# A change to a kernel

A Trainium2 kernel in raw Bass. Each change is traced through the code before it is run; then its result is given, and at the end why.

## The inputs

From the reference program:

~~~python
kernel_name = 'mk_hybrid_d1_jaxref_r8_04fd11'
~~~

The reference program's inputs, by name, type and shape:

~~~text
L0_attn_a_x: float32 [4, 1024, 128]
L0_attn_a_Wqkv: float32 [384, 128]
L0_attn_a_bqkv: float32 [384]
L0_attn_a_Wpre: float32 [16, 16]
L0_attn_a_Wpost: float32 [16, 16]
L0_attn_a_Wout: float32 [128, 128]
L0_attn_a_bout: float32 [128]
L0_attn_b_Wq: float32 [256, 128]
L0_attn_b_Wkv_down: float32 [64, 128]
L0_attn_b_Wk_up: float32 [256, 64]
L0_attn_b_Wv_up: float32 [256, 64]
L0_attn_b_Wo: float32 [128, 256]
L0_ffn_w_router: float32 [128]
L0_ffn_W_qkv: float32 [384, 128]
L0_ffn_W_out: float32 [128, 128]
L0_ffn_g1: float32 [128]
L0_ffn_g2: float32 [128]
L0_ffn_W1: float32 [341, 128]
L0_ffn_W2: float32 [341, 128]
L0_ffn_W3: float32 [128, 341]
~~~

## The kernel

This version passes the check below. Parts that the changes do not touch are left out, as marked.

~~~python
from contextlib import ExitStack
import numpy as np
import concourse.bass as bass
from concourse import mybir
ALU = mybir.AluOpType
ACT = mybir.ActivationFunctionType
AX = mybir.AxisListType
F32 = mybir.dt.float32
F16 = mybir.dt.float16
P = 128
NB, SEQ, D = 4, 1024, 128
TPB = SEQ // P
NT = NB * TPB
NTOK = NB * SEQ
CH = 512
NCH = NTOK // CH
HA, HDA = 16, 8
HB, HDB = 8, 32
RANK = 64
CAP = 64
DFF = 341
HALF = SEQ // 2
UNITS = 4
TILES = 4
JB = SEQ // P
TURN_T = UNITS * TILES
TURN_J = UNITS * JB
AHEAD_A = 10
AHEAD_B = 6
LAG = 3
FULL = (2, 4, 6)
SPLIT_RING, FULL_RING = 5, 3
# ... lines 33 to 38 stand in the diff
    eng.sem_inc(passed, 1)
class Store:
    def __init__(self, nc, stack):
        self.nc, self.stack, self.stage_sems = nc, stack, []
    def sem(self, name):
        self.stage_sems.append(self.nc.alloc_semaphore(name=name))
        return self.stage_sems[-1]
    def end_stage(self):
        self.nc.all_engine_barrier()
        self.nc.clear_and_free_semaphores(self.stage_sems)
        self.nc.all_engine_barrier()
        self.stage_sems = []
    def sb(self, stack, name, shape, dt=F32):
        return stack.enter_context(self.nc.sbuf_tensor(name, shape, dt))
    def ps(self, stack, name, shape, dt=F32):
        return stack.enter_context(self.nc.psum_tensor(name, shape, dt))
class LnWork:
    def __init__(self, st, stack, tag, xn):
        self.stats = st.sb(stack, tag + "_stats", [P, NT, 6])
        self.mv = st.sb(stack, tag + "_mv", [P, NT, 2])
        self.ve = st.sb(stack, tag + "_ve", [P, NT])
        self.sd = st.sb(stack, tag + "_sd", [P, NT])
        self.r0 = st.sb(stack, tag + "_r0", [P, NT])
        self.t0 = st.sb(stack, tag + "_t0", [P, NT])
        self.t1 = st.sb(stack, tag + "_t1", [P, NT])
        self.rstd = st.sb(stack, tag + "_rstd", [P, NT])
        self.xn = xn
        self.step = st.sem(tag + "_step")
        self.ve_ready = st.sem(tag + "_ve_ready")
        self.sd_ready = st.sem(tag + "_sd_ready")
        self.normed = st.sem(tag + "_normed")
def layernorm_vector(dve, w, x, wait_x):
    for t in range(NT):
        if t % TPB == 0:
            wait_x(t // TPB)
        last = dve.bn_stats(w.stats[:, t, :], x[:, t, :])
    last.then_inc(w.step, 1)
    dve.wait_ge(w.step, 1)
    for t in range(NT):
        last = dve.bn_aggr(w.mv[:, t, :], w.stats[:, t, :])
    last.then_inc(w.step, 1)
    dve.wait_ge(w.step, 2)
    dve.tensor_scalar(w.ve[:], w.mv[:, :, 1], LN_EPS, None, ALU.add).then_inc(w.ve_ready, 1)
# ... lines 82 to 85 left out
    for t in range(NT):
        dve.tensor_scalar(w.xn[:, t, :], x[:, t, :], w.mv[:, t, 0:1], w.rstd[:, t:t + 1],
                          ALU.subtract, ALU.mult).then_inc(w.normed, 1)
def newton_rsqrt(dve, step, n, v, r0, t0, t1, out):
    dve.wait_ge(step, n)
    dve.tensor_tensor(t0[:], r0[:], r0[:], ALU.mult).then_inc(step, 1)
    dve.wait_ge(step, n + 1)
    dve.tensor_tensor(t1[:], t0[:], v[:], ALU.mult).then_inc(step, 1)
    dve.wait_ge(step, n + 2)
    dve.tensor_scalar(t0[:], t1[:], -0.5, 1.5, ALU.mult, ALU.add).then_inc(step, 1)
    dve.wait_ge(step, n + 3)
    dve.tensor_tensor(out[:], r0[:], t0[:], ALU.mult).then_inc(step, 1)
# ... lines 98 to 100 left out
def prepare_a(st, io, x, qT, v, k_dram, wpre, wpost):
    nc = st.nc
    with ExitStack() as s:
        xn = st.sb(s, "a_xn", [P, NT, D])
        ln = LnWork(st, s, "lna", xn)
        ident = st.sb(s, "a_ident", [P, P])
# ... lines 107 to 110 left out
        rope = st.sb(s, "a_rope", [P, 4, SEQ])
        hT = st.sb(s, "a_hT", [P, NTOK])
        khi = st.sb(s, "a_khi", [P, NTOK], F16)
        klo = st.sb(s, "a_klo", [P, NTOK], F16)
        prod = st.sb(s, "a_prod", [P, 4, 2, CH])
        kT = st.sb(s, "a_kT", [P, 2, CH])
        tps = [st.ps(s, f"a_tps{i}", [P, CH]) for i in range(2)]
        qkps = [st.ps(s, f"a_qkps{i}", [P, CH]) for i in range(4)]
        vps = [st.ps(s, f"a_vps{i}", [P, CH]) for i in range(2)]
        x_in = [st.sem(f"a_x_in{b}") for b in range(NB)]
# ... lines 121 to 129 left out
        def _(sp):
            for b in range(NB):
                sp.dma_start(x[:, b * TPB:(b + 1) * TPB, :],
                             io["x"][b].rearrange("(t p) d -> p t d", p=P)).then_inc(x_in[b], 16)
            for b in range(NB):
                own = slice(b * SEQ, (b + 1) * SEQ)
                sp.wait_ge(klo_ready, 2 * b + 2)
                sp.dma_start(k_dram[0, :, own], khi[:, own]).then_inc(k_stored, 16)
                sp.dma_start(k_dram[1, :, own], klo[:, own]).then_inc(k_stored, 16)
            sp.wait_ge(k_stored, 32 * NB)
        @block.scalar
        def _(act):
            act.dma_start(ident[:], io["ident"]).then_inc(w_in, 16)
# ... lines 143 to 150 left out
            for c in range(NCH + 2):
                if c < NCH:
                    act.wait_ge(transposed, c + 1)
                    act.copy(hT[:, c * CH:(c + 1) * CH], tps[c % 2][:]).then_inc(hT_ready, 1)
                if 1 <= c <= NCH:
                    m = c - 1
                    act.wait_ge(v_done, m + 1)
                    act.copy(v[:, m * CH:(m + 1) * CH], vps[m % 2][:]).then_inc(v_kept, 1)
                if c >= 2:
                    m = c - 2
                    act.wait_ge(qk_summed, 2 * m + 2)
                    act.copy(khi[:, m * CH:(m + 1) * CH], kT[:, m % 2, :]).then_inc(khi_ready, 1)
        @block.tensor
        def _(pe):
            pe.wait_ge(w_in, 16 * LOADS)
            for c in range(NCH + 1):
                if c < NCH:
# ... lines 168 to 170 left out
                    for k in range(4):
                        last = pe.transpose(tps[c % 2][:, k * P:(k + 1) * P], ln.xn[:, 4 * c + k, :], ident[:])
                    last.then_inc(transposed, 1)
                if c >= 1:
# ... lines 175 to 178 left out
                    for k in range(4):
                        last = pe.matmul(vps[m % 2][:, k * D:(k + 1) * D],
                                         hT[:, m * CH + k * P:m * CH + (k + 1) * P], wv[:],
                                         start=(k == 0), stop=True, skip_group_check=True)
# ... lines 183 to 189 left out
        def _(dve):
            layernorm_vector(dve, ln, x, lambda b: dve.wait_ge(x_in[b], 16))
            dve.wait_ge(w_in, 16 * LOADS)
            for c in range(NCH):
                at = (c * CH) % SEQ
                for i in range(4):
# ... lines 196 to 198 left out
                    dve.scalar_tensor_tensor(out=prod[:, i, c % 2, :], in0=qkps[i][:], scalar=bqk[:, i:i + 1],
                                             in1=rope[:, i, at:at + CH], op0=ALU.add,
                                             op1=ALU.mult).then_inc(prod_ready, 1)
            for c in range(NCH):
                dve.wait_ge(v_kept, c + 1)
                vv = v[:, c * CH:(c + 1) * CH].rearrange("p (k d) -> p k d", k=4)
                dve.tensor_tensor(vv, vv, bv[:, None, :].broadcast_to([P, 4, D]), ALU.add)
        @block.gpsimd
        def _(pool):
            for c in range(NCH):
                pool.wait_ge(prod_ready, 4 * c + 2)
                pool.tensor_tensor(qT[:, c * CH:(c + 1) * CH], prod[:, 0, c % 2, :], prod[:, 1, c % 2, :],
                                   ALU.add).then_inc(qk_summed, 1)
# ... lines 212 to 214 left out
                pool.tensor_tensor(kT[:, c % 2, :], prod[:, 2, c % 2, :], prod[:, 3, c % 2, :],
                                   ALU.add).then_inc(qk_summed, 1)
                pool.wait_ge(khi_ready, c + 1)
                pool.wait_ge(qk_summed, 2 * c + 2)
                pool.tensor_tensor(klo[:, c * CH:(c + 1) * CH], kT[:, c % 2, :], khi[:, c * CH:(c + 1) * CH],
                                   ALU.subtract).then_inc(klo_ready, 1)
def attend_a(st, qT, v, k_dram, wpre, wpost, accT):
    nc = st.nc
    heads = NB * HA
    turns = heads // 2
    tpb = turns // NB
    with ExitStack() as s:
        probs = st.sb(s, "a_probs", [P, 4, SEQ])
        parts = st.sb(s, "a_parts", [P, 4, 2, SEQ], F16)
        pT = st.sb(s, "a_pT", [P, UNITS, 2, JB, HALF], F16)
# ... lines 230 to 233 left out
        kcur = st.sb(s, "a_kcur", [P, 2, SEQ], F16)
        qs = st.sb(s, "a_qs", [P, 2, 2, SEQ], F16)
        qtmp = st.sb(s, "a_qtmp", [P, SEQ])
        vs = st.sb(s, "a_vs", [P, 2, 2, JB, D], F16)
        vtmp = st.sb(s, "a_vtmp", [P, JB, D])
        score_ps = [st.ps(s, f"a_score_ps{i}", [P, SEQ]) for i in range(2)]
        out_ps = [st.ps(s, f"a_out_ps{i}", [P, HALF]) for i in range(2)]
# ... lines 241 to 259 left out
        def _(sp):
            def load_k(b):
                for part in range(2):
                    sp.dma_start(kcur[:, part, :], k_dram[part, :, bass.ds(b * SEQ, SEQ)]).then_inc(k_in, 16)
# ... lines 264 to 280 left out
            for b in range(NB):
# ... lines 282 to 284 left out
                for t in range(TURN_T):
                    if t == K_LOAD_AT and b + 1 < NB:
# ... lines 287 to 290 left out
        def _(pe):
            def scores(n, t):
# ... lines 293 to 297 left out
                cols = slice(half * HALF + k * P, half * HALF + (k + 1) * P)
# ... lines 299 to 304 left out
                for c in range(2):
                    kc = slice(c * CH, (c + 1) * CH)
                    pe.matmul(out[:, kc], q0, kcur[:, 0, kc], start=True, stop=False)
                    pe.matmul(out[:, kc], q0, kcur[:, 1, kc], start=False, stop=False)
                for c in range(2):
                    kc = slice(c * CH, (c + 1) * CH)
                    last = pe.matmul(out[:, kc], q1, kcur[:, 0, kc], start=False, stop=True)
                last.then_inc(scored, 1)
            def times_v(n, j):
                u, jb = j // JB, j % JB
                slot, half = u // 2, u % 2
                if jb == 0:
                    for k in range(TILES):
                        count = 16 * (UNITS * n + u + 1)
                        pe.wait_ge(hi_turned[k], count)
                        pe.wait_ge(lo_turned[k], count)
# ... lines 321 to 327 left out
                pe.matmul(out, vs[:, slot, 0, jb, :], hi, start=first, stop=False, skip_group_check=True)
                pe.matmul(out, vs[:, slot, 0, jb, :], lo, start=False, stop=False, skip_group_check=True)
                pe.matmul(out, vs[:, slot, 1, jb, :], hi, start=False, stop=final,
                          skip_group_check=True).then_inc(pv_done, 1)
# ... lines 332 to 344 left out
        def _(act):
            def exponentiate(n, t):
# ... lines 347 to 351 left out
                act.activation(probs[:, t % 4, :], score_ps[t % 2][:], ACT.Exp, bias=negmax[:, t:t + 1],
                               accum_out=den[:, t:t + 1]).then_inc(exp_done, 1)
                act.wait_ge(exp_done, T + 1)
                act.mul(dens[:, t:t + 1], den[:, t:t + 1], 1.0 / PSCALE).then_inc(dens_ready, 1)
            def scale_q(g):
                if not (isinstance(g, int) and g == 0):
                    wait_apart(act, act_passed, q_step, 2 * g)
                act.activation(qtmp[:], qT[:, bass.ds((g // HA) * SEQ, SEQ)], ACT.Copy,
# ... lines 360 to 376 left out
        def _(dve):
            def row_max(n, t):
                n, t = n + t // TURN_T, t % TURN_T
                dve.wait_ge(scored, TURN_T * n + t + 1)
                dve.tensor_reduce(negmax[:, t:t + 1], score_ps[t % 2][:], AX.X, ALU.max,
# ... lines 382 to 386 left out
            def low(n, t):
# ... lines 388 to 392 left out
                dve.scalar_tensor_tensor(out=parts[:, t % 4, 1, :], in0=probs[:, t % 4, :],
                                         scalar=rden[:, t:t + 1], in1=parts[:, t % 4, 0, :],
                                         op0=ALU.mult, op1=ALU.subtract).then_inc(lo_ready, 1)
            def keep(n, half):
                dve.wait_ge(pv_done, TURN_J * n + (3 + half) * JB)
                to = accT[:, bass.ds((n // tpb) * SEQ + half * HALF, HALF)]
                dve.tensor_tensor(to, out_ps[half][:], to, ALU.add).then_inc(out_kept, 1)
# ... lines 400 to 424 left out
        def _(pool):
            def q_part(g, slot, i, first=False):
                if i == 0:
# ... lines 428 to 430 left out
                    pool.tensor_scalar(qs[:, slot, 0, :], qtmp[:], 1.0, 1.0, ALU.mult,
                                       ALU.mult).then_inc(q_step, 1)
                else:
                    pool.wait_ge(q_step, 2 * g + 1)
                    pool.tensor_tensor(qs[:, slot, 1, :], qtmp[:], qs[:, slot, 0, :],
                                       ALU.subtract).then_inc(q_step, 1)
            def v_part(g, slot, i, first=False):
                b, h = g // HA, g % HA
                if i == 0:
                    src = v[:, bass.ds(b * SEQ, SEQ)].rearrange("p (j d) -> p j d", j=JB)
                    w = wpost[:, bass.ds(h * D, D)][:, None, :].broadcast_to([P, JB, D])
                    pool.tensor_tensor(vtmp[:], src, w, ALU.mult).then_inc(v_step, 1)
                elif i == 1:
# ... lines 444 to 446 left out
                    pool.tensor_scalar(vs[:, slot, 0, :, :], vtmp[:], 1.0, 1.0, ALU.mult,
                                       ALU.mult).then_inc(v_step, 1)
                else:
                    pool.wait_ge(v_step, 3 * g + 2)
                    pool.tensor_tensor(vs[:, slot, 1, :, :], vtmp[:], vs[:, slot, 0, :, :],
                                       ALU.subtract).then_inc(v_step, 1)
            def high(n, t):
# ... lines 454 to 456 left out
                pool.tensor_scalar(parts[:, t % 4, 0, :], probs[:, t % 4, :], rden[:, t:t + 1], 1.0,
                                   ALU.mult, ALU.mult).then_inc(hi_ready, 1)
# ... lines 459 to 475 left out
def attend_b(st, q_dram, k_dram, v_all, oT, ident):
    nc = st.nc
    heads = NB * HB
# ... lines 479 to 490 left out
    with ExitStack() as s:
        probs = st.sb(s, "b_probs", [P, TURN_T, SEQ])
        pT = st.sb(s, "b_pT", [P, SPLIT_RING, 2, HALF], F16)
# ... lines 494 to 497 left out
        qs = st.sb(s, "b_qs", [P, 2, SEQ], F16)
        ks = st.sb(s, "b_ks", [P, 2, SEQ], F16)
        vs = st.sb(s, "b_vs", [P, 2, JB, vw], F16)
        v32 = st.sb(s, "b_v32", [P, 2, JB, HDB])
        score_ps = [st.ps(s, f"b_score_ps{i}", [P, SEQ]) for i in range(2)]
        turn_ps = [st.ps(s, f"b_turn_ps{i}", [P, HALF]) for i in range(TURN_BANKS)]
        out_ps = st.ps(s, "b_out_ps", [P, HALF])
# ... lines 505 to 519 left out
        def _(sp):
            def load_head(g, slot):
                for part in range(4):
                    rows = slice(part * HDB, (part + 1) * HDB)
                    sp.dma_start(qs[rows, slot, :], q_dram[part // 2, bass.ds(g, 1)]
                                 .rearrange("o d t -> (o d) t")).then_inc(qk_in[slot], 16)
                    sp.dma_start(ks[rows, slot, :], k_dram[part % 2, bass.ds(g, 1)]
# ... lines 527 to 534 left out
        def _(pe):
            def scores(n, t):
# ... lines 537 to 541 left out
                cols = slice(half * HALF + k * P, half * HALF + (k + 1) * P)
                if t % 8 == 0:
                    pe.wait_ge(qk_in[slot], 128 * (n + 1))
                for c in range(2):
                    kc = slice(c * CH, (c + 1) * CH)
# ... lines 547 to 549 left out
            def turn(n, j):
                u, jb = j // JB, j % JB
                if jb == 0:
                    pe.wait_ge(normed, TURN_T * n + TILES * (u + 1))
                if not (isinstance(n, int) and n == 0 and j < TURN_BANKS):
                    wait_parts(pe, n, bank_before(j))
                for k in range(TILES):
                    last = pe.transpose(turn_ps[j % TURN_BANKS][:, k * P:(k + 1) * P],
                                        probs[:, TILES * u + k, jb * P:(jb + 1) * P], ident[:])
                last.then_inc(turned, 1)
# ... lines 560 to 565 left out
            def times_v(n, j):
# ... lines 567 to 576 left out
                if jb in FULL:
                    for i in range(2):
                        own = slice(i * HALF // 2, (i + 1) * HALF // 2)
                        last = pe.matmul(out_ps[at + i * HDB:at + (i + 1) * HDB, own], v32[:, slot, jb, :],
                                         pT32[:, full_index(j) % FULL_RING, own], start=False, stop=False,
                                         skip_group_check=True)
                else:
                    rows, ring = slice(at, at + vw), split_index(j) % SPLIT_RING
                    pe.matmul(out_ps[rows, :], vs[:, slot, jb, :], pT[:, ring, 0, :], start=jb == 0, stop=False,
                              skip_group_check=True)
                    last = pe.matmul(out_ps[rows, :], vs[:, slot, jb, :], pT[:, ring, 1, :], start=False,
                                     stop=jb == JB - 1, skip_group_check=True)
                last.then_inc(pv_done, 1)
            def one_turn(n, first, last):
                for t in range(TURN_T):
                    if not (last and t + AHEAD_B >= TURN_T):
                        scores(n, t + AHEAD_B)
                    for j in (2 * t, 2 * t + 1):
                        turn(n, j)
# ... lines 596 to 606 left out
        def _(act):
            def exponentiate(n, t):
# ... lines 609 to 612 left out
                act.activation(probs[:, t, :], score_ps[t % 2][:], ACT.Exp, bias=negmax[:, t:t + 1],
                               accum_out=den[:, t:t + 1]).then_inc(exp_done, 1)
            def copy_block(n, j):
# ... lines 616 to 619 left out
                if not (isinstance(n, int) and n == 0 and i < ring):
                    before = kind[i - ring] + (TURN_J * n if i >= ring else TURN_J * n - TURN_J)
                    act.wait_ge(pv_done, before + 1)
                to = pT32[:, i % ring, :] if full else pT[:, i % ring, 0, :]
                act.copy(to, turn_ps[j % TURN_BANKS][:]).then_inc(copied, 1)
# ... lines 625 to 637 left out
        def _(dve):
            def row_max(n, t):
                n, t = n + t // TURN_T, t % TURN_T
                dve.wait_ge(scored, TURN_T * n + t + 1)
                dve.tensor_reduce(negmax[:, t:t + 1], score_ps[t % 2][:], AX.X, ALU.max,
# ... lines 643 to 647 left out
            def low(n, j):
# ... lines 649 to 652 left out
                dve.tensor_tensor(pT[:, ring, 1, :], turn_ps[j % TURN_BANKS][:], pT[:, ring, 0, :],
                                  ALU.subtract).then_inc(lo_ready, 1)
            def keep(n, u):
                slot, half = u // 2, u % 2
                rows = slice(slot * vw, (slot + 1) * vw)
                dve.wait_ge(pv_done, TURN_J * n + (u + 1) * JB)
                dve.tensor_copy(oT[rows, bass.ds(n * SEQ + half * HALF, HALF)],
# ... lines 660 to 680 left out
        def _(pool):
            def prepare_v(n, slot, first):
                if not first:
                    wait_apart(pool, pool_passed, pv_done, TURN_J * n - TURN_J + 2 * JB * (slot + 1))
                own = v_all[:, bass.ds(2 * n + slot, 1), :, :].rearrange("p o j d -> p (o j) d")
                pool.tensor_copy(vs[:, slot, :, :], own).then_inc(v_step, 1)
                pool.tensor_tensor(v32[:, slot, :, :], own[:, :, :HDB], own[:, :, HDB:], ALU.add).then_inc(v_step, 1)
            def normalise(n, t):
                wait_apart(pool, pool_passed, rden_ready, TURN_T * n + t + 1)
                pool.tensor_scalar(probs[:, t, :], probs[:, t, :], rden[:, t:t + 1], PSCALE,
                                   ALU.mult, ALU.mult).then_inc(normed, 1)
# ... lines 692 to 699 left out
def project_a(st, io, x, accT):
    nc = st.nc
    with ExitStack() as s:
        wout = st.sb(s, "pa_wout", [P, D])
        bout = st.sb(s, "pa_bout", [P, D])
        xb = st.sb(s, "pa_xb", [P, NT, D])
        y = [st.ps(s, f"pa_y{i}", [P, 4, D]) for i in range(2)]
        w_in, y_done, bias_added, y_read = (st.sem("pa_w_in"), st.sem("pa_y_done"),
                                            st.sem("pa_bias_added"), st.sem("pa_y_read"))
        block = s.enter_context(nc.Block())
        @block.sync
        def _(sp):
            sp.dma_start(wout[:], io["wout_T"]).then_inc(w_in, 16)
            sp.dma_start(bout[:], io["bout"].broadcast_to([P, D])).then_inc(w_in, 16)
        @block.tensor
        def _(pe):
            pe.wait_ge(w_in, 32)
            for c in range(NCH):
                if c >= 2:
                    pe.wait_ge(y_read, c - 1)
                for k in range(4):
                    t = 4 * c + k
                    last = pe.matmul(y[c % 2][:, k, :], accT[:, t * P:(t + 1) * P], wout[:],
                                     start=(k == 0), stop=True, skip_group_check=True)
                last.then_inc(y_done, 1)
        @block.gpsimd
        def _(pool):
            pool.wait_ge(w_in, 32)
            for c in range(NCH):
                pool.tensor_tensor(xb[:, 4 * c:4 * c + 4, :], x[:, 4 * c:4 * c + 4, :],
                                   bout[:, None, :].broadcast_to([P, 4, D]), ALU.add).then_inc(bias_added, 1)
        @block.vector
        def _(dve):
            for c in range(NCH):
                dve.wait_ge(bias_added, c + 1)
                dve.wait_ge(y_done, c + 1)
                dve.scalar_tensor_tensor(out=x[:, 4 * c:4 * c + 4, :], in0=y[c % 2][:], scalar=1.0 / PSCALE,
                                         in1=xb[:, 4 * c:4 * c + 4, :], op0=ALU.mult,
                                         op1=ALU.add).then_inc(y_read, 1)
def route(st, io, tag, x, xn, oh, ohT, xsel, xh):
    nc = st.nc
    with ExitStack() as s:
        ln = LnWork(st, s, tag + "ln", xn)
        ident = st.sb(s, tag + "ident", [P, P])
# ... lines 744 to 759 stand in the diff
        @block.sync
        def _(sp):
            sp.dma_start(wr[:], io["w_router"].broadcast_to([P, D])).then_inc(w_in, 16)
            sp.dma_start(iota[:], io["iota"]).then_inc(w_in, 16)
            sp.dma_start(below[:], io["below"]).then_inc(w_in, 16)
            sp.dma_start(ident[:], io["ident"]).then_inc(w_in, 16)
        @block.scalar
        def _(act):
            layernorm_scalar(act, ln)
            for c in range(NCH):
                act.wait_ge(ohT_done, c + 1)
# ... lines 771 to 777 stand in the diff
            def junk_slot(width):
                used[0] += 1
# ... lines 780 to 786 stand in the diff
            for t in range(NT):
# ... lines 788 to 821 stand in the diff
                pool.tensor_scalar(oh[:, t, :], iota[:, b % 2, :], rank[:, t:t + 1], None,
                                   ALU.is_equal).then_inc(oh_ready, 1)
        @block.tensor
        def _(pe):
            pe.wait_ge(w_in, 64)
            pe.wait_ge(junked, NT)
            def rows(b):
                for i in range(TPB):
                    t = b * TPB + i
# ... lines 831 to 854 stand in the diff
    with ExitStack() as s:
        def sb(name, shape):
            return st.sb(s, tag + name, shape)
        def sem(name):
            return st.sem(tag + name)
        ident = sb("ident2", [P, P])
        g = sb("g", [P, 2, D])
        wqkv = sb("wqkv", [P, 3, D])
        wout, w12 = sb("wout", [P, D]), sb("w12", [P, 2, 3 * P])
        w3 = sb("w3", [P, 3, D])
        headm, pairm = sb("headm", [P, HA]), sb("pairm", [P, D])
        causal = sb("causal", [P, CAP])
        sq, ss, ve = sb("sq", [P, 2, D]), sb("ss", [P, 2]), sb("ve", [P, 2])
        sd, r0, t0, t1, rms = (sb(n, [P, 2]) for n in ("sd", "r0", "t0", "t1", "rms"))
        hn, hnT, qT = sb("hn", [P, 2, D]), sb("hnT", [P, 2, QK]), sb("qT", [P, 2 * QK])
        kx, vx = sb("kx", [P, NB, HA, CAP]), sb("vx", [P, NB, D])
        sm, mx = sb("sm", [P, 2, HA, CAP]), sb("mx", [P, 2, HA])
        pr_, dn, rd = sb("pr", [P, 2, HA, CAP]), sb("dn", [P, 2, HA]), sb("rd", [P, 2, HA])
        pT = sb("pT", [P, 2, HA // 2, P])
        o, oT = sb("o", [P, 2, D]), sb("oT", [P, 2, QK])
        xa, mid = sb("xa", [P, 2, D]), sb("mid", [P, 2, D])
        e, u = sb("e", [P, 3, 2 * QK]), sb("u", [P, 3, 2 * QK])
        delta = sb("delta", [P, 2, D])
        twice = sb("twice", [P, NB, 2, CAP])
        A, B, C, E = (st.ps(s, tag + n, [P, CH]) for n in "ABCE")
        wide = [st.ps(s, f"{tag}wide{i}", [P, SEQ]) for i in range(2)]
        w_in, step, var_ready, root_ready = sem("w2_in"), sem("step"), sem("var_ready"), sem("root_ready")
        twice_kept = sem("twice_kept")
        hn_ready, hnT_done, hnT_kept, qkv_done = (sem("hn_ready"), sem("hnT_done"), sem("hnT_kept"),
                                                  sem("qkv_done"))
        qT_kept, kx_ready, vx_ready, att_done = sem("qT_kept"), sem("kx_ready"), sem("vx_ready"), sem("att_done")
        shifted, exped, probs_ready = sem("shifted"), sem("exped"), sem("probs_ready")
        pT_done, pT_kept, o_done, o_kept = sem("pT_done"), sem("pT_kept"), sem("o_done"), sem("o_kept")
        oT_done, oT_kept, xa_done = sem("oT_done"), sem("oT_kept"), sem("xa_done")
        up_done, up_exped, u_ready, ff_done = sem("up_done"), sem("up_exped"), sem("u_ready"), sem("ff_done")
        delta_ready, put_done, put_read = sem("delta_ready"), sem("put_done"), sem("put_read")
        block = s.enter_context(nc.Block())
        LOADS = 10
        @block.sync
        def _(sp):
            for to, name in ((ident, "ident"), (g, "g"), (wqkv, "fqkv_T"), (wout, "fout_T"), (w12, "w12_T"),
# ... lines 896 to 899 left out
        def _(dve):
# ... lines 901 to 905 left out
            def rms_rows(src, half):
                for pr in range(2):
                    last = dve.scalar_tensor_tensor(out=sq[:, pr, :], in0=src[:, pr, :], scalar=1.0, in1=src[:, pr, :],
                                                    op0=ALU.mult, op1=ALU.mult, accum_out=ss[:, pr:pr + 1])
                chained(last)
                dve.tensor_scalar(ve[:], ss[:], 1.0 / D, RMS_EPS, ALU.mult, ALU.add).then_inc(var_ready, 1)
# ... lines 912 to 916 left out
                for pr in range(2):
                    last = dve.scalar_tensor_tensor(out=hn[:, pr, :], in0=src[:, pr, :], scalar=rms[:, pr:pr + 1],
                                                    in1=g[:, half, :], op0=ALU.mult, op1=ALU.mult)
                last.then_inc(hn_ready, 1)
            dve.wait_ge(w_in, 16 * (LOADS - 1))
            rms_rows(xsel, 0)
            dve.wait_ge(qkv_done, 1)
            for b in range(NB):
                k = E[:, b * CAP:(b + 1) * CAP][:, None, :].broadcast_to([P, HA, CAP])
                dve.tensor_tensor(kx[:, b, :, :], k, headm[:, :, None].broadcast_to([P, HA, CAP]),
                                  ALU.mult).then_inc(kx_ready, 1)
            dve.tensor_tensor(vx[:], C[:].rearrange("p (b d) -> p b d", b=NB),
                              pairm[:, None, :].broadcast_to([P, NB, D]), ALU.mult).then_inc(vx_ready, 1)
            for pr in range(2):
                dve.wait_ge(att_done, pr + 1)
                w = wide[pr][:].rearrange("p (h k) -> p h k", h=HA)
                chained(dve.tensor_tensor(sm[:, pr], w, causal[:, None, :].broadcast_to([P, HA, CAP]), ALU.add))
                chained(dve.tensor_reduce(mx[:, pr], sm[:, pr], AX.X, ALU.max))
                dve.tensor_tensor(sm[:, pr], sm[:, pr], mx[:, pr, :, None].broadcast_to([P, HA, CAP]),
                                  ALU.subtract).then_inc(shifted, 1)
            for pr in range(2):
                dve.wait_ge(exped, pr + 1)
                chained(dve.tensor_reduce(dn[:, pr], pr_[:, pr], AX.X, ALU.add))
                chained(dve.reciprocal(rd[:, pr], dn[:, pr]))
                dve.tensor_tensor(pr_[:, pr], pr_[:, pr], rd[:, pr, :, None].broadcast_to([P, HA, CAP]),
                                  ALU.mult).then_inc(probs_ready, 1)
# ... lines 943 to 946 left out
            chained(dve.tensor_tensor(mid[:], xsel[:], xa[:], ALU.add))
            rms_rows(mid, 1)
            dve.wait_ge(up_exped, 1)
            chained(dve.tensor_scalar(e[:], e[:], 1.0, None, ALU.add))
            chained(dve.reciprocal(e[:], e[:]))
            a3, b3 = (w[:, 0:6 * QK].rearrange("p (c t) -> p c t", c=3) for w in wide)
            chained(dve.tensor_tensor(e[:], a3, e[:], ALU.mult))
            dve.tensor_tensor(u[:], b3, e[:], ALU.mult).then_inc(u_ready, 1)
            dve.wait_ge(ff_done, 1)
            dve.tensor_tensor(delta[:], A[:, 0:2 * D].rearrange("p (r d) -> p r d", r=2), xa[:],
                              ALU.add).then_inc(delta_ready, 1)
            for c in range(NCH):
                dve.wait_ge(put_done, c + 1)
                dve.tensor_tensor(x[:, 4 * c:4 * c + 4, :],
                                  (B, C, E)[c % 3][:].rearrange("p (k d) -> p k d", k=4),
                                  xh[:, 4 * c:4 * c + 4, :], ALU.add).then_inc(put_read, 1)
        @block.scalar
        def _(act):
# ... lines 965 to 969 left out
            act.copy(twice[:], A[:, 0:2 * QK].rearrange("p (b t) -> p b t", b=NB)[:, :, None, :]
                     .broadcast_to([P, NB, 2, CAP])).then_inc(twice_kept, 1)
            act.copy(hnT[:], A[:, 0:2 * QK].rearrange("p (r t) -> p r t", r=2)).then_inc(hnT_kept, 1)
            act.wait_ge(qkv_done, 1)
            act.copy(qT[:], B[:, 0:2 * QK]).then_inc(qT_kept, 1)
# ... lines 975 to 977 left out
            for pr in range(2):
                act.wait_ge(pT_done, pr + 1)
                act.copy(pT[:, pr], wide[pr][:].rearrange("p (h t) -> p h t", t=P)).then_inc(pT_kept, 1)
            act.wait_ge(oT_done, 1)
            act.copy(oT[:], B[:, 0:2 * QK].rearrange("p (r t) -> p r t", r=2)).then_inc(oT_kept, 1)
            root(1)
            act.wait_ge(hnT_done, 2)
            act.copy(hnT[:], E[:, 0:2 * QK].rearrange("p (r t) -> p r t", r=2)).then_inc(hnT_kept, 1)
# ... lines 986 to 989 left out
        def _(pe):
            def turned(half, to):
                pe.wait_ge(hn_ready, half + 1)
                for pr in range(2):
                    last = pe.transpose(to[:, pr * QK:(pr + 1) * QK], hn[:, pr, :], ident[:])
# ... lines 995 to 1001 left out
            for b in range(NB):
# ... lines 1003 to 1005 left out
            for pr in range(2):
                pe.wait_ge(kx_ready, 2 * pr + 2)
                for b in (2 * pr, 2 * pr + 1):
                    rows = slice((b % 2) * CAP, (b % 2 + 1) * CAP)
                    for c in range(2):
                        last = pe.matmul(wide[pr][rows, c * CH:(c + 1) * CH], qT[:, b * CAP:(b + 1) * CAP],
                                         kx[:, b, c * HA // 2:(c + 1) * HA // 2, :], start=True, stop=True)
                last.then_inc(att_done, 1)
            for pr in range(2):
                pe.wait_ge(probs_ready, pr + 1)
                for h in range(HA // 2):
                    last = pe.transpose(wide[pr][:, h * P:(h + 1) * P], pr_[:, pr, 2 * h:2 * h + 2, :], ident[:])
                last.then_inc(pT_done, 1)
            pe.wait_ge(vx_ready, 1)
            for pr in range(2):
                pe.wait_ge(pT_kept, pr + 1)
                for b in (2 * pr, 2 * pr + 1):
                    rows = slice((b % 2) * CAP, (b % 2 + 1) * CAP)
                    for h in range(HA // 2):
                        last = pe.matmul(A[rows, pr * D + 2 * h * HDA:pr * D + 2 * (h + 1) * HDA],
                                         pT[:, pr, h, rows], vx[:, b, 2 * h * HDA:2 * (h + 1) * HDA],
# ... lines 1027 to 1029 left out
            for pr in range(2):
                last = pe.transpose(B[:, pr * QK:(pr + 1) * QK], o[:, pr, :], ident[:])
# ... lines 1032 to 1049 left out
            for c in range(NCH):
                if c >= 3:
                    pe.wait_ge(put_read, c - 2)
                for k in range(4):
                    t = 4 * c + k
                    last = pe.matmul((B, C, E)[c % 3][:, k * D:(k + 1) * D], ohT[:, t, :],
                                     delta[:, t // (2 * TPB), :], start=True, stop=True)
                last.then_inc(put_done, 1)
def feed_forward(st, io, tag, x):
    with ExitStack() as s:
        ohT = st.sb(s, tag + "ohT", [P, NT, P])
        xsel = st.sb(s, tag + "xsel", [P, 2, D])
        xh = st.sb(s, tag + "xh", [P, NT, D])
        with ExitStack() as r:
            xn = st.sb(r, tag + "xn", [P, NT, D])
            oh = st.sb(r, tag + "oh", [P, NT, P])
            route(st, io, tag, x, xn, oh, ohT, xsel, xh)
        picked_block(st, io, tag, x, ohT, xsel, xh)
def prepare_b(st, io, x, q_dram, k_dram, v_all):
    nc = st.nc
    with ExitStack() as s:
        xn = st.sb(s, "b_xn", [P, NT, D])
        ln = LnWork(st, s, "lnb", xn)
        ident = st.sb(s, "b_ident", [P, P])
# ... lines 1074 to 1077 left out
        parts = st.sb(s, "b_parts", [P, 2, 4, 2, CH], F16)
        tps = st.ps(s, "b_tps", [P, CH])
        lps = st.ps(s, "b_lps", [RANK, CH])
        qkps = [st.ps(s, f"b_qkps{i}", [P, CH]) for i in range(4)]
        vps = [st.ps(s, f"b_vps{i}", [P, CH]) for i in range(2)]
# ... lines 1083 to 1087 left out
        scale = float(HDB) ** -0.5
        @block.sync
        def _(sp):
            for to, name in ((ident, "ident"), (wq, "bq_T"), (wdown, "bdown_T"), (wk, "bk_T"), (wv, "bv_T")):
                sp.dma_start(to[:], io[name]).then_inc(w_in, 16)
            for c in range(NCH):
                b, at = c // 2, c % 2 * CH
                for i in range(4):
                    sp.wait_ge(lo_made, 6 * c + i + 1)
                    dram = q_dram if i < 2 else k_dram
                    for part in range(2):
                        h0 = b * HB + i % 2 * 4
                        to = dram[part, h0:h0 + 4].rearrange("h d t -> (h d) t")[:, at:at + CH]
                        sp.dma_start(to, parts[:, c % 2, i, part, :]).then_inc(stored[c % 2], 16)
# ... lines 1102 to 1104 left out
        def _(pe):
            pe.wait_ge(w_in, 80)
            for c in range(NCH):
                pe.wait_ge(ln.normed, 4 * c + 4)
                for k in range(4):
                    if c and k == 0:
                        pe.wait_ge(hT_ready, c)
                    last = pe.transpose(tps[:, k * P:(k + 1) * P], xn[:, 4 * c + k, :], ident[:])
# ... lines 1113 to 1135 left out
        def v_view(c, i, part):
            b, j = c // 2, c % 2 * 4 + 2 * i
            return v_all[:, b * HB:(b + 1) * HB, j:j + 2, part * HDB:(part + 1) * HDB].rearrange(
                "p h j d -> p j h d")
        @block.scalar
        def _(act):
            layernorm_scalar(act, ln)
            for c in range(NCH):
# ... lines 1144 to 1146 left out
                act.copy(hT[:, c % 2, :], tps[:]).then_inc(hT_ready, 1)
# ... lines 1148 to 1150 left out
                act.copy(lat[:, c % 2, :], lps[:]).then_inc(lat_ready, 1)
# ... lines 1152 to 1157 left out
                for i in range(2):
                    act.wait_ge(v_done, 2 * c + i + 1)
                    src = vps[i][:].rearrange("p (j h d) -> p j h d", j=2, h=HB)
                    for k in range(2):
                        last = act.copy(v_view(c, i, 0)[:, k], src[:, k])
                    last.then_inc(hi_made, 1)
        @block.vector
        def _(dve):
            layernorm_vector(dve, ln, x, lambda b: None)
            for c in range(NCH):
                for i in range(4):
                    dve.wait_ge(hi_made, 6 * c + i + 1)
                    dve.scalar_tensor_tensor(out=parts[:, c % 2, i, 1, :], in0=qkps[i][:],
                                             scalar=scale if i < 2 else 1.0, in1=parts[:, c % 2, i, 0, :],
                                             op0=ALU.mult, op1=ALU.subtract).then_inc(lo_made, 1)
                for i in range(2):
                    dve.wait_ge(hi_made, 6 * c + i + 5)
                    src = vps[i][:].rearrange("p (j h d) -> p j h d", j=2, h=HB)
                    for k in range(2):
                        last = dve.tensor_tensor(v_view(c, i, 1)[:, k], src[:, k], v_view(c, i, 0)[:, k],
                                                 ALU.subtract)
                    last.then_inc(lo_made, 1)
def project_b(st, io, x, oT):
    nc = st.nc
    with ExitStack() as s:
        wo = st.sb(s, "pb_wo", [P, HB // 2, D])
        y = [st.ps(s, f"pb_y{i}", [P, 4, D]) for i in range(2)]
# ... lines 1185 to 1190 left out
        def _(pe):
            pe.wait_ge(w_in, 16)
            for c in range(NCH):
                if c >= 2:
                    pe.wait_ge(y_read, c - 1)
                for k in range(4):
                    b, at = c // 2, (c % 2 * 4 + k) * P
                    for h in range(HB // 2):
                        col = (b * HB // 2 + h) * SEQ + at
# ... lines 1200 to 1203 left out
        def _(dve):
            for c in range(NCH):
                dve.wait_ge(y_done, c + 1)
                dve.scalar_tensor_tensor(out=x[:, 4 * c:4 * c + 4, :], in0=y[c % 2][:], scalar=1.0 / PSCALE,
                                         in1=x[:, 4 * c:4 * c + 4, :], op0=ALU.mult,
                                         op1=ALU.add).then_inc(y_read, 1)
def store_x(st, x, out):
    nc = st.nc
    stored = st.sem("stored")
    with nc.Block() as block:
        @block.sync
        def _(sp):
            for b in range(NB):
                sp.dma_start(out[b].rearrange("(t p) d -> p t d", p=P),
                             x[:, b * TPB:(b + 1) * TPB, :]).then_inc(stored, 16)
            sp.wait_ge(stored, 16 * NB)
def build(nc, io, out, stage=4):
    with ExitStack() as whole:
        st = Store(nc, whole)
        x = st.sb(whole, "x", [P, NT, D])
        ka_dram = nc.dram_tensor("ka_parts", (2, P, NTOK), F16, kind="Internal").ap()
# ... lines 1225 to 1238 left out
        if stage > 2:
            q_dram = nc.dram_tensor("q_parts", (2, NB * HB, HDB, SEQ), F16, kind="Internal").ap()
            k_dram = nc.dram_tensor("k_parts", (2, NB * HB, HDB, SEQ), F16, kind="Internal").ap()
            with ExitStack() as s:
                v_all = st.sb(s, "v_all", [P, NB * HB, JB, 2 * HDB], F16)
                prepare_b(st, io, x, q_dram, k_dram, v_all)
                oT = st.sb(s, "oT", [P, NB * HB // 2 * SEQ])
# ... lines 1246 to 1253 left out
def load_ident(st, io, ident):
    loaded = st.sem("zb_loaded")
    with st.nc.Block() as block:
        @block.sync
        def _(sp):
            sp.dma_start(ident[:], io["ident"]).then_inc(loaded, 16)
# ... lines 1260 to 1265 left out
def layouts(i):
    f = np.float32
    rows = np.ascontiguousarray
# ... lines 1269 to 1274 left out
    ang = np.arange(SEQ, dtype=f)[:, None] * inv[None, :]
# ... lines 1276 to 1282 left out
    return {
        "x": rows(i["L0_attn_a_x"]),
        "ident": np.eye(P, dtype=f),
        "wqk_T": rows(np.stack([wqkv[p].T for p in picks], axis=1)),
        "wv_T": rows(wqkv[2 * D:].T),
        "bqk": rows(np.stack([bqkv[p] for p in picks], axis=1)),
        "bv": rows(bqkv[None, 2 * D:]),
        "rope": rows(rope),
        "wpre": rows(np.repeat(i["L0_attn_a_Wpre"].T, HDA, axis=0)),
        "wpost": rows(np.repeat(i["L0_attn_a_Wpost"].T, HDA, axis=1).reshape(1, -1)),
        "wout_T": rows(i["L0_attn_a_Wout"].T),
        "bout": rows(i["L0_attn_a_bout"][None]),
        "w_router": rows(i["L0_ffn_w_router"][None]),
        "iota": rows(np.broadcast_to(np.stack([np.r_[np.arange(CAP), -np.ones(CAP)],
                                               np.r_[-np.ones(CAP), np.arange(CAP)]]), (P, 2, P)).astype(f)),
        "below": np.tril(np.ones((P, P), f), -1),
        "g": rows(np.stack([i["L0_ffn_g1"], i["L0_ffn_g2"]])[None]),
        "fqkv_T": rows(np.stack([i["L0_ffn_W_qkv"][k * D:(k + 1) * D].T for k in range(3)], axis=1)),
        "fout_T": rows(i["L0_ffn_W_out"].T),
        "w12_T": rows(np.stack([pad(i["L0_ffn_W1"]).T, pad(i["L0_ffn_W2"]).T], axis=1)),
        "w3_T": rows(pad(i["L0_ffn_W3"].T).reshape(3, P, D).transpose(1, 0, 2)),
        "headm": (np.kron(np.eye(HA), np.ones((HDA, 1))) * HDA ** -0.5).astype(f),
        "pairm": np.tile(np.kron(np.eye(2), np.ones((CAP, HDA))), (1, HA // 2)).astype(f),
        "causal": np.tile(np.triu(np.full((CAP, CAP), -1e30), 1), (2, 1)).astype(f),
        "bq_T": rows(i["L0_attn_b_Wq"].T.reshape(D, 2, P)),
        "bdown_T": rows(i["L0_attn_b_Wkv_down"].T),
        "bk_T": rows(i["L0_attn_b_Wk_up"].T.reshape(RANK, 2, P)),
        "bv_T": rows(i["L0_attn_b_Wv_up"].T),
        "wo_T": rows(np.repeat(i["L0_attn_b_Wo"].T.reshape(HB // 2, 2, 1, HDB, D), 2, axis=2)
                     .reshape(HB // 2, P, D).transpose(1, 0, 2)),
    }
def kernel(**inputs):
# ... lines 1315 to 1320 left out
    out = nc.dram_tensor("out_dram", (NB, SEQ, D), F32, kind="ExternalOutput").ap()
# ... lines 1322 to 1324 left out
~~~

## The check

Each version is built for the chip and then run in the instruction-level simulator with its race detector on. The run must end, and the outputs must be finite and agree with the reference within bounds. A version can fail by a data race, a semaphore race, a deadlock, NaN or inf, wrong values, a read of memory that it has not written, or a refusal by the build. The simulator fills memory that was never written with NaN and refuses most reads of bytes that still belong to an earlier tile.

## Change 1, to the kernel above

~~~diff
--- before.py
+++ after.py
@@ -33,6 +33,7 @@
 TURN_BANKS = 3
 PSCALE = 2.0 ** 14
 K_LOAD_AT = 8
+GT_RING = 4
 LN_EPS, RMS_EPS = 1e-5, 1e-6
 def wait_apart(eng, passed, sem, value):
     eng.wait_ge(sem, value)
@@ -744,16 +745,21 @@
         wr = st.sb(s, tag + "wr", [P, D])
         iota = st.sb(s, tag + "iota", [P, 2, 2 * CAP])
         below = st.sb(s, tag + "below", [P, P])
-        junk = st.sb(s, tag + "junk", [P, 4, SEQ])
+        junk = st.sb(s, tag + "junk", [P, 4, P])
+        greater = st.sb(s, tag + "greater", [P, GT_RING, SEQ], F16)
+        ones = st.sb(s, tag + "ones", [P, 1], F16)
         score = st.sb(s, tag + "score", [P, NT])
-        part = st.sb(s, tag + "part", [P, NT, 4])
+        part = st.sb(s, tag + "part", [P, NT, 3])
         rank = st.sb(s, tag + "rank", [P, NT])
         row = [st.ps(s, f"{tag}row{i}", [P, SEQ]) for i in range(2)]
-        sel = [st.ps(s, f"{tag}sel{i}", [P, D]) for i in range(2)]
+        sel = st.ps(s, tag + "sel", [P, 2, D])
+        passed_by = st.ps(s, tag + "passed_by", [P, NT])
         tps = [st.ps(s, f"{tag}tps{i}", [P, 4, P]) for i in range(2)]
         w_in, row_ready, rank_ready = st.sem(tag + "w_in"), st.sem(tag + "row_ready"), st.sem(tag + "rank_ready")
         junked = st.sem(tag + "junked")
-        zeroed = st.sem(tag + "zeroed")
+        compared, counted = st.sem(tag + "compared"), st.sem(tag + "counted")
+        totalled, last_oh_ready = st.sem(tag + "totalled"), st.sem(tag + "last_oh_ready")
+        tables = st.sem(tag + "tables")
         oh_ready, ohT_done, ohT_kept, sel_done = (st.sem(tag + "oh_ready"), st.sem(tag + "ohT_done"),
                                                   st.sem(tag + "ohT_kept"), st.sem(tag + "sel_done"))
         block = s.enter_context(nc.Block())
@@ -771,7 +777,7 @@
                 act.copy(ohT[:, 4 * c:4 * c + 4, :], tps[c % 2][:]).then_inc(ohT_kept, 1)
             for pr in range(2):
                 act.wait_ge(sel_done, pr + 1)
-                act.copy(xsel[:, pr, :], sel[pr][:])
+                act.copy(xsel[:, pr, :], sel[:, pr, :])
         @block.vector
         def _(dve):
             used = [0]
@@ -780,7 +786,6 @@
                 if used[0] > 4:
                     dve.wait_ge(junked, used[0] - 4)
                 return junk[:, used[0] % 4, 0:width]
-            dve.memset(part[:], 0.0).then_inc(zeroed, 1)
             layernorm_vector(dve, ln, x, lambda b: None)
             dve.wait_ge(w_in, 64)
             dve.wait_ge(ln.normed, NT)
@@ -788,34 +793,48 @@
                 dve.scalar_tensor_tensor(out=junk_slot(D), in0=xn[:, t, :], scalar=1.0, in1=wr[:], op0=ALU.mult,
                                          op1=ALU.mult, accum_out=score[:, t:t + 1]).then_inc(junked, 1)
             dve.wait_ge(junked, NT)
-            dve.wait_ge(zeroed, 1)
+            dve.wait_ge(tables, TPB + 1)
+            def finish(b):
+                own = slice(b * TPB, (b + 1) * TPB)
+                dve.wait_ge(compared, TPB * (b + 1))
+                dve.wait_ge(junked, NT + TPB * (b + 1))
+                dve.tensor_reduce(rank[:, own], part[:, own, :], AX.X, ALU.add).then_inc(totalled, 1)
+                dve.wait_ge(totalled, b + 1)
+                dve.wait_ge(counted, (TPB - 1) * (b + 1))
+                later = slice(b * TPB + 1, (b + 1) * TPB)
+                dve.tensor_tensor(rank[:, later], rank[:, later], passed_by[:, later],
+                                  ALU.subtract).then_inc(rank_ready, 1)
             for b in range(NB):
                 dve.wait_ge(row_ready, b + 1)
                 bc = row[b % 2]
                 for i in range(TPB):
                     t = b * TPB + i
                     own = score[:, t:t + 1]
-                    if i > 0:
-                        dve.tensor_scalar(junk_slot(i * P), bc[:, 0:i * P], own, None, ALU.is_ge, ALU.add,
-                                          accum_out=part[:, t, 0:1]).then_inc(junked, 1)
-                    if i < TPB - 1:
-                        dve.tensor_scalar(junk_slot(SEQ - (i + 1) * P), bc[:, (i + 1) * P:], own, None,
-                                          ALU.is_gt, ALU.add, accum_out=part[:, t, 1:2]).then_inc(junked, 1)
-                    mine = bc[:, i * P:(i + 1) * P]
-                    dve.tensor_scalar(junk_slot(P), mine, own, None, ALU.is_gt, ALU.add,
-                                      accum_out=part[:, t, 2:3]).then_inc(junked, 1)
-                    dve.scalar_tensor_tensor(out=junk_slot(P), in0=mine, scalar=own, in1=below[:],
-                                             op0=ALU.is_equal, op1=ALU.mult,
-                                             accum_out=part[:, t, 3:4]).then_inc(junked, 1)
-                dve.wait_ge(junked, used[0])
-                dve.tensor_reduce(rank[:, b * TPB:(b + 1) * TPB], part[:, b * TPB:(b + 1) * TPB, :],
-                                  AX.X, ALU.add).then_inc(rank_ready, 1)
+                    if t >= GT_RING:
+                        before = t - GT_RING
+                        dve.wait_ge(counted, (TPB - 1) * (before // TPB) + min(before % TPB + 1, TPB - 1))
+                    dve.tensor_scalar(greater[:, t % GT_RING, i * P:], bc[:, i * P:], own, None, ALU.is_gt,
+                                      ALU.add, accum_out=part[:, t, 1:2]).then_inc(compared, 1)
+                    dve.scalar_tensor_tensor(out=junk_slot(P), in0=bc[:, i * P:(i + 1) * P], scalar=own,
+                                             in1=below[:], op0=ALU.is_equal, op1=ALU.mult,
+                                             accum_out=part[:, t, 2:3]).then_inc(junked, 1)
+                    if i == 2 and b:
+                        finish(b - 1)
+            finish(NB - 1)
+            dve.wait_ge(rank_ready, NB)
+            for t in range(NT - TPB, NT):
+                dve.tensor_scalar(oh[:, t, :], iota[:, (NB - 1) % 2, :], rank[:, t:t + 1], None,
+                                  ALU.is_equal).then_inc(last_oh_ready, 1)
         @block.gpsimd
         def _(pool):
+            pool.memset(ones[:], 1.0).then_inc(tables, 1)
+            for i in range(TPB):
+                pool.memset(part[:].rearrange("p (b i) k -> p b i k", i=TPB)[:, :, i, 0],
+                            float(i * P)).then_inc(tables, 1)
             pool.wait_ge(w_in, 64)
             pool.wait_ge(ln.normed, NT)
             pool.tensor_tensor(xh[:], x[:], xn[:], ALU.add)
-            for t in range(NT):
+            for t in range(NT - TPB):
                 b = t // TPB
                 if t % TPB == 0:
                     pool.wait_ge(rank_ready, b + 1)
@@ -831,24 +850,48 @@
                     last = pe.transpose(row[b % 2][:, i * P:(i + 1) * P],
                                         score[:, t:t + 1].broadcast_to([P, P]), ident[:])
                 last.then_inc(row_ready, 1)
-            rows(0)
-            rows(1)
-            for b in range(NB):
+            def count(b):
                 for i in range(TPB):
                     t = b * TPB + i
-                    pe.wait_ge(oh_ready, t + 1)
-                    last = pe.matmul(sel[b // 2][:], oh[:, t, :], xn[:, t, :], start=t % (2 * TPB) == 0,
+                    pe.wait_ge(compared, t + 1)
+                    for j in range(i + 1, TPB):
+                        last = pe.matmul(passed_by[:, b * TPB + j:b * TPB + j + 1],
+                                         greater[:, t % GT_RING, j * P:(j + 1) * P], ones[:],
+                                         start=b == 0 and i == 0 and j == 1, stop=True,
+                                         skip_group_check=True)
+                    if i < TPB - 1:
+                        last.then_inc(counted, 1)
+            def pick(b):
+                for i in range(TPB):
+                    t = b * TPB + i
+                    if b < NB - 1:
+                        pe.wait_ge(oh_ready, t + 1)
+                    else:
+                        pe.wait_ge(last_oh_ready, i + 1)
+                    last = pe.matmul(sel[:, b // 2, :], oh[:, t, :], xn[:, t, :], start=t % (2 * TPB) == 0,
                                      stop=t % (2 * TPB) == 2 * TPB - 1)
                     if t % (2 * TPB) == 2 * TPB - 1:
                         last.then_inc(sel_done, 1)
-                if b + 2 < NB:
-                    rows(b + 2)
+            def turn(b):
                 for c in (2 * b, 2 * b + 1):
                     if c >= 2:
                         pe.wait_ge(ohT_kept, c - 1)
                     for k in range(4):
                         last = pe.transpose(tps[c % 2][:, k, :], oh[:, 4 * c + k, :], ident[:])
                     last.then_inc(ohT_done, 1)
+            pe.wait_ge(tables, TPB + 1)
+            rows(0)
+            rows(1)
+            for b in range(NB):
+                count(b)
+                if b + 2 < NB:
+                    pe.wait_ge(junked, NT + TPB * (b + 1))
+                    rows(b + 2)
+                if b >= 1:
+                    pick(b - 1)
+                    turn(b - 1)
+            pick(NB - 1)
+            turn(NB - 1)
 def picked_block(st, io, tag, x, ohT, xsel, xh):
     nc = st.nc
     QK = 2 * CAP
~~~

### Trace

1. The diff in order.
 - Constant `GT_RING = 4`.
 - `route` buffers: `junk` shrinks to `[P, 4, P]`. New: `greater` `[P, 4, SEQ]` F16 and `ones` F16. `part` goes to 3 columns. `sel` becomes one PSUM tensor, and `passed_by` `[P, NT]` is new PSUM. `zeroed` goes; `compared`, `counted`, `totalled`, `last_oh_ready`, `tables` come.
 - ACT: the copy reads `sel[:, pr, :]`.
 - DVE: the memset goes; one compare and one equality op per tile, `finish(b)`, and the last 8 one-hot tiles.
 - Pool: memsets of `ones` and `part[..., 0]`; its one-hot loop stops at 24.
 - PE: `count`, `pick`, `turn` in a new order.

2. Space. `junk` falls from 16 KiB to 2 KiB per partition and `greater` adds 8 KiB, so SBUF shrinks. PSUM: `row` is 2 x 2 banks, `tps` 2, `sel` 1 KiB, `passed_by` 128 B. With a bank per small tensor that is 4+1+1+2 = 8. Folding `sel` into one tensor frees the bank that `passed_by` takes.

3. Arithmetic. Is the rank still right? An earlier token counts when its score is >= own. For tile i that is i*128 minus the earlier tokens that own beats. `greater` for tile i holds `bc > own` for columns from `i * P`, and the matmul sums it over partitions q, giving each token of tile j the number of tile-i tokens it beats. The rank is `part[0]` = i*128, plus greater in tiles >= i, plus equal below, minus `passed_by`. This agrees. Values 0/1 are exact in F16; `accum_out` goes to F32 `part`.

4. Accumulation bits. Only b=0, i=0, j=1 has `start`. It clears the whole bank, so each later column overwrites at its first write (i=0) and adds afterwards. Columns 8b are never written, and `later` begins at `b * TPB + 1`, so they are never read.

5. First writers. `ones` and `part[..., 0]` are Pool writes with 1+8 increments of `tables`; DVE and PE wait for 9. Columns 1 and 2 of `part` are accumulator outputs, and `finish` waits for `compared` 8(b+1) and `junked` 32+8(b+1) before the reduce.

6. `greater` ring. Compare t=4 waits `counted` 1; t=8 waits 5; t=11 has before=7 and waits min(8,7)=7. Tile i=7 has no matmul; its write is ordered before t=11 by the `compared` 8 wait in `finish(0)`, called at t=10. At t=31, before=27 gives 21+4=25. The ring closes.

7. `row` reuse. `rows(2)` overwrites `row[0]` after `compared` 8 (in `count(0)`) and `junked` 40, which cover both reads of batch 0. Closed by these waits.

8. Deadlock? DVE at t=20 needs `counted` 15, from `count(2)`, behind `pick(0)` and `turn(0)`. These need `oh_ready` 8, which needs `rank_ready` 1 from `finish(0)` at t=10. `finish(1)` at t=18 needs 14, from `count(1)`. The last is `finish(3)` with 28, from `count(3)`, behind `pick(2-1)`. Then `pick(3)` waits `last_oh_ready`, raised after `rank_ready` 4. No cycle.

9. `sel` now shares a bank between its two halves. Does ACT read half 0 while PE writes half 1? ACT first passes its loop over 8 chunks with `act.wait_ge(ohT_done, c + 1)`; `ohT_done` 8 comes from `turn(3)`, after `pick(3)`. The Trainium skill's TensorE page states that matmuls complete in program order. All `sel` writes have ended. The start at t=16 clears bits, not the finished data of half 0.

10. `passed_by` is also one bank, written by PE for all four batches and read by DVE per batch. Does anything keep `count(b)` off it while `finish(b-1)` reads? Take b=1. DVE issues compares t=8, 9, 10, raising `compared` to 11, then calls `finish(0)`. That waits `compared` 8, `junked` 40, `totalled` 1 and `counted` 7, then reads `passed_by[:, 1:8]`.

11. PE at that point: `count(0)` ended at `counted` 7; it waits `junked` 40, runs `rows(2)`, and enters `count(1)`. `pe.wait_ge(compared, 9)`, 10 and 11 are all met by increments raised before the read. It writes columns 9..15 (seven matmuls), 10..15 (six), 11..15 (five). No PE wait in this stretch looks at `rank_ready`, and `finish(0)` asks for only 7 of `counted`, while these raise it to 8, 9, 10. Nothing orders them either way.

12. The bytes are disjoint (columns 1..7 against 9..15), but both accesses cover all 128 partitions of one bank. The skill's PSUM page says a TensorE write and a VectorE read of one bank and quadrant at once collide even at disjoint columns, and that guarding must be by bank. Timing does not clear it: the t=10 matmuls start when compare 10 ends, while DVE needs only a 128-column op, a 24-element reduce and the read, well under a microsecond, about the length of five weight loads and matmuls.

13. Later batches. For b=2, `count(2)` comes after `pick(0)` and `turn(0)`, which order it after `finish(0)` but not after `finish(1)`; t=16..18 can again write during that read. For b=3 the same holds with `finish(2)`. `finish(3)` waits 28, when every count is over, and is safe.

14. Weighing. Values, ring, tables, deadlock and the `sel` bank close on printed lines. The open place is `passed_by`: PE writes of tiles 8b to 8b+2 against the DVE read of batch b-1, one bank, no semaphore between. The forecast is a race by PSUM bank; the doubt is whether the check counts disjoint columns of a bank, or these instants miss each other.

Verdict before the run: it fails with a data race (chance of passing: 40 in 100).

### Result

The version failed with a data race.

~~~text
PsumBankConflict: PSUM bank conflict (core 0): DVE READ(f1_passed_by) and the earlier PE WRITE(f1_passed_by) both use PSUM bank 5, partitions 0-31, and nothing orders them: the earlier instruction is PE instruction #6342 and engine DVE is only synchronized with PE instructions through #6316.
Prior Instruction I-4435 :  PE Matmult out=[dt.float32@f1_passed_by_set+15:[[32, 128], [1, 1]]] in=[dt.float16@f1_ones_set:[[1, 128], [1, 1]], dt.float16@f1_greater_set+2944:[[4096, 128], [1, 128]]] start_tensor_calc=False stop_tensor_calc=True tile_size=(128, 128) tile_position=(0, 0)  update:S[f1_counted]++1
Current Instruction I-4194 : DVE TensorTensor wait:S[f1_counted]>=7 out=[dt.float32@f1_rank_set+1:[[32, 128], [1, 7]]] in=[dt.float32@f1_rank_set+1:[[32, 128], [1, 7]], dt.float32@f1_passed_by_set+1:[[32, 128], [1, 7]]] op=AluOpType.subtract  update:S[f1_rank_ready]++1
~~~

## Trying a fix

Steps 10 to 12 already found it: the message's DVE TensorTensor with `f1_counted` >= 7 is the subtract of `finish(0)`, and PE instruction #6342, writing `f1_passed_by_set+15` from tile 10's slot (offset 2944), belongs to `count(1)`; both use bank 5. Before `count(b)`, PE must wait for `rank_ready` b.

~~~diff
--- before.py
+++ after.py
@@ -852,4 +852,6 @@
                 last.then_inc(row_ready, 1)
             def count(b):
+                if b:
+                    pe.wait_ge(rank_ready, b)
                 for i in range(TPB):
                     t = b * TPB + i
~~~

`rank_ready` b is raised by the subtract that reads `passed_by`, so every write of `count(b)` now follows it; `counted` 7b already orders earlier writes before it. The new risk is a deadlock. `finish(b - 1)` follows compare 8b+2, whose ring wait is 7b, met by `count(b - 1)`, and `rows(b)` is issued before `count(b)`. No cycle results. Another fault hidden behind this one is the main doubt. Chance of passing: 88 in 100.

The patched version passed the check.

The run confirms that the added `pe.wait_ge(rank_ready, b)` orders the accesses and closes no cycle; the patched version was not run on a chip. It cures the fault for all batches, since `finish(3)` has no later count. It gives up the overlap of the first matmuls of `count(b)` with compares `8b+1` and `8b+2` and with `finish(b - 1)`. The printed lines show no other place to mend.

## Why change 1 failed

The rule comes from the message and the PSUM skill page: a TensorE write and a VectorE read of one bank and quadrant at once collide even at disjoint columns. On a chip that overlap gives error 1004, and the colliding read mostly gets wrong data; whether these instants overlap on a chip was not tried.

Before the change no such pair existed: DVE's own compares put the counts over the earlier tiles into `part` in SBUF, and `rank` was reduced from there.

The trace in hindsight. Steps 10 to 12 decided it, by the real cause. The timing estimate in step 12 was a guess and was not needed. Step 14's doubt over disjoint columns is settled: the checker counts the bank and partitions. Its other doubt, whether the instants miss each other, does not matter to the checker, which asks for an order. The exposure of later batches in step 13 follows from the code; the message shows only the first pair, so those were not seen in a run, and the patched version orders them too.

To carry over. When a PSUM tensor starts to serve several batches whose columns are disjoint, check by bank and quadrant, not by column, that the consumer's read of one batch is ordered against the producer's writes of the next.
